# A change to a kernel

A Trainium2 kernel in raw Bass. Each change is traced through the code before it is run; then its result is given, and at the end why.

## The inputs

From the reference program:

~~~python
kernel_name = 'mk_gnn_preln_d2_gnn_r64_0ac7a0'
~~~

The reference program's inputs, by name, type and shape:

~~~text
x: float32 [10000, 512]
src: int32 [5000]
dst: int32 [5000]
edge_type_8: int32 [5000]
edge_weight: float32 [5000]
L0_gnn_basis0: float32 [4, 512, 512]
L0_gnn_comp0: float32 [8, 4]
L0_gnn_bias0: float32 [512]
L0_gnn_loop0: float32 [512, 512]
L0_gnn_basis1: float32 [4, 512, 512]
L0_gnn_comp1: float32 [8, 4]
L0_gnn_bias1: float32 [512]
L0_gnn_loop1: float32 [512, 512]
L1_gnn_W: float32 [512, 512]
L1_gnn_b: float32 [512]
~~~

## The kernel

This version passes the check below. Parts that the changes do not touch are left out, as marked.

~~~python
from contextlib import ExitStack
import concourse.bass as bass
from concourse import mybir
P = 128
ALU = mybir.AluOpType
ACT = mybir.ActivationFunctionType
F32 = mybir.dt.float32
F16 = mybir.dt.float16
I32 = mybir.dt.int32
AX_X = mybir.AxisListType.X
EPS = 1e-5
SCALE = 64.0
def wait(eng, sem, value):
    if not isinstance(value, int) or value > 0:
        eng.wait_ge(sem, value)
def inside(t, count):
    return not isinstance(t, int) or 0 <= t < count
def steps(eng, tiles, unroll, lead, step, tail=0, before_last=None, after_last=None):
    for k in range(-lead, unroll):
        step(0, k)
    with eng.Fori(1, tiles // unroll - 1) as i:
        for k in range(unroll):
            step(i, k)
    for k in range(unroll + tail):
        if before_last is not None and k < unroll:
            before_last(k - unroll)
        step(tiles // unroll - 1, k)
        if after_last is not None and k < unroll:
            after_last(k - unroll)
def ahead_of(step, lead, at_once=0):
    def run(k):
        if k == at_once - lead:
            for j in range(-lead, k):
                step(0, j)
        if k >= at_once - lead:
            step(0, k)
    return run
class NodePass:
    def __init__(self, number, tile0, evac0, norm0=None, ln0=None, unit0=None, unroll=8, ahead=4):
        self.number, self.tile0, self.evac0 = number, tile0, evac0
        self.norm0, self.ln0, self.unit0, self.unroll = norm0, ln0, unit0, unroll
        self.ahead = ahead
    def set_rings(self, x, x_in, x_before, other, other_in, results, stored, stores_before):
        self.x, self.x_in, self.x_before = x, x_in, x_before
        self.other, self.other_in = other, other_in
        self.results, self.stored, self.stores_before = results, stored, stores_before
class EdgePass:
    def __init__(self, number, tile0, evac0, norm0, ln0=None, unit0=None):
        self.number, self.tile0, self.evac0 = number, tile0, evac0
        self.norm0, self.ln0, self.unit0 = norm0, ln0, unit0
def gnn_kernel(nc, x, src, dst, etype, weight, basis0, comp0, bias0, loop0,
               basis1, comp1, bias1, loop1, w2t, bias2, out):
    N, D = x.shape
    E = src.shape[0]
    R, B = comp0.shape
    KC = D // P
    NT = 80
    NP = N // NT
    GT = 2
    U = 8
    XS, OS = 4, 2
    EC = 40
    EP = E // EC
    ET = -(-((E + R * (P - 1)) // P) // U) * U
    GS, MS = 4, 4
    LEAD = 6
    WIDE = D + 4
    ROWS = N + P
    FULL = NP // 16 * 16
    BLOCKS = R * KC
    ZS = 4
    assert NP * NT == N and EP * EC == E and NP <= P and EP <= P and ET == 48 and R == NT // U - 2 and B == 4
    acc1 = nc.dram_tensor("acc1", (ROWS, D), F32, kind="Internal").ap()
    acc2 = nc.dram_tensor("acc2", (ROWS, WIDE), F32, kind="Internal").ap()
    acc3 = nc.dram_tensor("acc3", (ROWS, D), F32, kind="Internal").ap()
    A = NodePass(0, 0, 0, norm0=0, ln0=0, unit0=0)
    Bp = EdgePass(0, NT, 0, norm0=NT, ln0=NT, unit0=NT // GT)
    C = NodePass(1, NT + ET, NT)
    Dp = EdgePass(1, 2 * NT + ET, ET, norm0=NT + ET)
    Fp = EdgePass(2, 2 * NT + 2 * ET, 2 * NT, norm0=NT + 2 * ET, ln0=NT + ET, unit0=NT // GT + ET)
    Z = NodePass(2, 2 * NT + 3 * ET, 2 * NT + ET, norm0=NT + 3 * ET, ln0=NT + 2 * ET, unit0=NT // GT + 2 * ET,
                 unroll=2 * U, ahead=6)
    with ExitStack() as ctx:
        def sb(name, shape, dt):
            return ctx.enter_context(nc.sbuf_tensor(name, shape, dt))
        def psum(name, shape):
            return ctx.enter_context(nc.psum_tensor(name, shape, F32))
        def sem(name):
            return ctx.enter_context(nc.semaphore(name))
        rel_w = sb("rel_w", [P, R * 2 * KC * D], F16)
        node_w = [sb(f"node_w{n}", [P, 2, KC, D], F16) for n in range(2)]
        basis = sb("basis", [P, B, KC, D], F32)
        combined = sb("combined", [P, 2, D], F32)
        comp = [sb(f"comp{n}", [P, R * B], F32) for n in range(2)]
        bias = [sb(f"bias{n}", [P, D], F32) for n in range(3)]
        bias_rows = basis[:, 1, 0:2, :]
        xring = sb("xring", [P, XS, GT, WIDE], F32)
        gring = sb("gring", [P, XS, GT, D], F32)
        oring = sb("oring", [P, OS, GT, WIDE], F32)
        scaled_bias = basis[:, 0, :, :]
        edge_ring = sb("edge_ring", [P, (GS + MS) * WIDE], F32)
        rows = edge_ring[:, 0:GS * WIDE].rearrange("p (s d) -> p s d", s=GS)
        msgs = edge_ring[:, GS * WIDE:(GS + MS) * WIDE].rearrange("p (s d) -> p s d", s=MS)
        mix = sb("mix", [P, 2, P], F32)
        index_now = sb("index_now", [P, U, 2], I32)
        act = sb("act", [P, 2, D], F32)
        actT = sb("actT", [P, 2, 2, D], F16)
        stats = sb("stats", [P, U, 6], F32)
        moments = sb("moments", [P, U, 2], F32)
        std = sb("std", [P, U], F32)
        rstd = sb("rstd", [P, U], F32)
        nmean = sb("nmean", [P, U], F32)
        eps = sb("eps", [P, 1], F32)
        same = sb("same", [P, ET, P], F16)
        rec = sb("rec", [P, 4, ET], F32)
        index = sb("index", [P, ET, 2], I32)
        tile_rel = sb("tile_rel", [P, ET], I32)
# ... lines 118 to 120 left out
        before = oring[:, 1, 1, 0:P]
# ... lines 122 to 140 left out
        def over_rel_w(slots, width):
            found = []
            for _ in range(slots):
                a = taken[0]
                taken[0] = a + 2 * GT * width
                found.append(rel_w[:, a:a + 2 * GT * width].bitcast(F32).rearrange("p (g d) -> p g d", g=GT))
            return found
# ... lines 148 to 154 left out
        psT = psum("psT", [P, 2, D])
        psZ = psum("psZ", [P, ZS, D])
        psS = psum("psS", [P, 2, D])
# ... lines 158 to 192 left out
        rel_free = sem("rel_free")
# ... lines 194 to 201 left out
        dis_put = sem("dis_put")
        gathered = [sem(f"gathered{s}") for s in range(GS)]
        index_put = sem("index_put")
        pool_turn = sem("pool_turn")
        added = sem("added")
        stat = sem("stat")
        moment = sem("moment")
        deviation = sem("deviation")
        inverse = sem("inverse")
        inverse_d = sem("inverse_d")
        shift = sem("shift")
        normed = sem("normed")
        mixed = sem("mixed")
        turned = sem("turned")
        hi_done = sem("hi_done")
        lo_done = sem("lo_done")
        product = sem("product")
        evac_v = sem("evac_v")
        evac_s = sem("evac_s")
        bias_row = sem("bias_row")
# ... lines 222 to 232 left out
        PARTS = ((0, FULL), (FULL, NP))
        CH = 5
        CHUNKS = EC // CH
        PICK_END = CHUNKS - A.ahead + 1
# ... lines 237 to 241 left out
        SG = 3
# ... lines 243 to 281 left out
            def load(ring, arrived, table, width, i, s):
                for a, b in PARTS:
                    source = table[a:b, bass.ds((i * len(ring) + s) * (GT * width), GT * width)]
                    sp.dma_start(ring[s][a:b, :, 0:width], source.rearrange("p (g d) -> p g d", g=GT))\
                      .then_inc(arrived[s], 16)
            def store(pp, table, width, i, s):
                n = s % len(pp.results)
                for a, b in PARTS:
                    target = table[a:b, bass.ds((i * len(pp.x) + s) * (GT * width), GT * width)]
                    sp.dma_start(target.rearrange("p (g d) -> p g d", g=GT), pp.results[n][a:b, :, 0:width])\
                      .then_inc(pp.stored[n], 16)
            def hold(condition, value):
                sp.wait_ge(condition, value)
                if not isinstance(value, int):
                    sp.sem_inc(sp_turn, 1)
# ... lines 297 to 299 left out
                def turn(i, s, more):
                    if more:
                        release(i * slots + s)
                        load_group(i + 1, s)
                    done(i * slots + s)
                    store_group(i, s)
# ... lines 306 to 311 left out
            def store_a(i, s):
                store(A, acc1_nodes, D, i, s)
                for a, b in PARTS:
                    target = acc3_nodes[a:b, bass.ds((i * XS + s) * (GT * D), GT * D)]
                    sp.dma_start(target.rearrange("p (g d) -> p g d", g=GT),
                                 zeros[a:b, 0:D].unsqueeze(1).to_broadcast([b - a, GT, D])).then_inc(tables_zeroed, 16)
            def load_a(i, s):
                load(A.x, A.x_in, x_nodes, D, i, s)
            def load_third_matrix():
                sp.wait_ge(split_lo, 1 + KC)
                sp.dma_start(raw[0], w2t.rearrange("(c p) d -> p c d", p=P)).then_inc(loops_in[2], 16)
# ... lines 323 to 344 left out
            def load_c_table(i, s):
                load(C.x, C.x_in, acc1_nodes, D, i, s)
            def load_c_other(i, s):
                load(C.other, C.other_in, x_nodes, D, i, s)
            def load_c(i, s):
                load_c_table(i, s)
                load_c_other(i, s)
# ... lines 352 to 360 left out
            def done_c(q):
                hold(dis_put, q + 1)
                hold(evac_v, C.evac0 + GT * q + GT)
            def release_c(q):
                hold(turned, C.tile0 + GT * q + GT)
                hold(evac_v, C.evac0 + GT * q + GT)
            node_pass(C, load_c, release_c, lambda i, s: store(C, acc2_nodes, WIDE, i, s), done_c)
            def load_z_table(i, s):
                load(Z.x, Z.x_in, acc2_nodes, WIDE, i, s)
            def load_z_other(i, s):
                load(Z.other, Z.other_in, acc3_nodes, D, i, s)
            def load_z(i, s):
                load_z_table(i, s)
                load_z_other(i, s)
# ... lines 375 to 383 left out
            def done_z(q):
                hold(finished, GT * q + GT)
# ... lines 386 to 392 left out
        def _(pool):
# ... lines 394 to 407 left out
            pool.wait_ge(pool_const, 7)
            def hold(condition, value):
                pool.wait_ge(condition, value)
                if not isinstance(value, int):
                    pool.sem_inc(pool_turn, 1)
            def edge_steps(ep, table, width, sums, sum_width, ready):
                def step(i, k):
                    g = i * U + k + LEAD
                    if inside(g, ET):
                        s = (k + LEAD) % GS
                        pool.tensor_copy(index_now[:, (k + LEAD) % U, :], index[:, bass.ds(g, 1), :]
                                         .rearrange("p a b -> p (a b)")).then_inc(index_put, 1)
                        hold(index_put, ep.number * ET + g + 1)
                        if not isinstance(g, int) or g >= GS:
                            hold(normed, ep.norm0 + g - GS + 1)
                            hold(mixed, ep.number * ET + g - GS + 1)
                        pool.indirect_dma_start(
                            rows[:, s, 0:width], None, table,
                            bass.IndirectOffsetOnAxis(ap=index_now[:, (k + LEAD) % U, 0:1], axis=0))\
                            .then_inc(gathered[s], 16)
                    t = i * U + k
                    if inside(t, ET):
                        if ep is Fp:
                            hold(evac_v, ep.evac0 + t + 1)
                        else:
                            hold(evac_s, ep.evac0 + t + 1)
                        if isinstance(t, int) and t == 0:
                            ready()
                        else:
                            hold(added, 16 * (ep.number * ET + t))
                        pool.indirect_dma_start(
                            sums, bass.IndirectOffsetOnAxis(ap=index_now[:, k % U, 1:2], axis=0),
                            msgs[:, k % MS, 0:sum_width], None, compute_op=ALU.add).then_inc(added, 16)
# ... lines 441 to 443 left out
            def combine(layer, i, k):
# ... lines 445 to 452 left out
                if k in low_at[layer]:
# ... lines 454 to 456 left out
                    pool.tensor_tensor(rel_w[:, bass.ds(at + (KC + kc) * D, D)], combined[:, kc % 2, :],
                                       rel_w[:, bass.ds(at + kc * D, D)], ALU.subtract).then_inc(rel_free, 1)
            def compare(i, k):
                if k in (3, 6):
                    h = (k - 3) // 3
                    n = 2 * (i - 1) + h
                    hold(same_done, n + 1)
                    pool.tensor_tensor(low[h], same[:, bass.ds(SG * n, SG), :],
                                       earlier.unsqueeze(1).to_broadcast([P, SG, P]), ALU.mult)\
                        .then_inc(lower_done, 1)
                if k in (0, 3):
                    h = k // 3
                    dst = rec[:, 1, bass.ds(SG * (2 * (i - 1) + h), SG)].unsqueeze(2).to_broadcast([P, SG, P])
                    pool.tensor_tensor(diag[h], ident[:, :].unsqueeze(1).to_broadcast([P, SG, P]), dst, ALU.mult)\
                        .then_inc(spread, 1)
# ... lines 472 to 476 left out
            def ready_b():
                pool.wait_ge(tables_zeroed, 16 * (3 + 2 * NT // GT))
                for s in range(OS):
                    pool.wait_ge(stored[s], 32 * (NT // GT // OS))
            steps(pool, ET, U, LEAD, edge_steps(Bp, x, D, acc1, D, ready_b))
            def step_c(i, k):
                a = i * U + k + 2
                if k % GT == 0 and inside(a, NT):
# ... lines 485 to 496 left out
            def ready_d():
                pool.wait_ge(message_ends, 1)
                for s in range(OS):
                    pool.wait_ge(stored[s], 32 * 2 * (NT // GT // OS))
# ... lines 501 to 523 left out
        def _(sc):
            def split_high_of_matrix(n, chunks, done_with):
                sc.wait_ge(loops_in[n], 16)
                wait(sc, product, done_with)
                sc.activation(node_w[n % 2][:, 0, chunks, :], raw[n % 2][:, chunks, :], ACT.Copy, scale=SCALE)\
                  .then_inc(split_hi, 1)
# ... lines 530 to 534 left out
            def std_unit(pp, n, col, width):
                per = width
                sc.wait_ge(moment, pp.ln0 + per * n + per)
                sc.activation(std[:, col:col + width], moments[:, col:col + width, 1], ACT.Sqrt,
                              bias=eps[:, 0:1]).then_inc(deviation, 1)
            def split_high(pp, t, k):
                sc.wait_ge(turned, pp.tile0 + t + 1)
                wait(sc, product, pp.tile0 + t - 1)
                sc.activation(actT[:, k % 2, 0, :], psT[:, k % 2, :], ACT.Relu if pp is C else ACT.Copy)\
                  .then_inc(hi_done, 1)
            def hold(condition, value):
                sc.wait_ge(condition, value)
                sc.sem_inc(act_turn, 1)
            def scale_bases(layer, i, kc):
                n = BLOCKS * layer + (i - 1) * KC + kc
                if kc == 0:
                    sc.wait_ge(basis_in[layer], 16 * B * (KC if layer else 1))
                hold(rel_summed, n + 1)
                for h in range(2):
                    sc.activation(term[kc % 2][h], basis[:, 2 * h, kc, :], ACT.Copy,
                                  scale=comp[layer][:, bass.ds((i - 1) * B + 2 * h, 1)]).then_inc(bases_scaled, 1)
            def round_block(layer, i, kc):
                n = BLOCKS * layer + (i - 1) * KC + kc
                hold(rel_summed, n + 3)
                sc.activation(rel_w[:, bass.ds((i - 1) * (2 * KC * D) + kc * D, D)], combined[:, kc % 2, :], ACT.Copy)\
                  .then_inc(rel_high, 1)
            def node_step(pp, i, k):
# ... lines 562 to 565 left out
                if pp.ln0 is not None and inside(a, NT):
                    c = (k + 2) % U
                    q, j = (k + 2) % pp.unroll // GT, k % GT
                    if j == 0:
                        sc.wait_ge(shift, pp.unit0 + i * (pp.unroll // GT) + (k + 2) // GT + 1)
                    wait(sc, turned, pp.tile0 + a - 1)
                    sc.activation(act[:, c % 2, :], pp.x[q][:, j, 0:D], ACT.Relu,
                                  scale=rstd[:, c:c + 1], bias=nmean[:, c:c + 1]).then_inc(normed, 1)
                    if pp is Z:
                        if not isinstance(a, int) or a >= 4:
                            sc.wait_ge(g_biased, NT // GT + a - 3)
                        sc.activation(scaled_bias[:, c % 4, :], bias[2][:, :], ACT.Copy,
                                      scale=pp.x[q][:, j, D:D + 1]).then_inc(bias_scaled, 1)
                if pp is Z and inside(t - 2, NT):
                    q, j = (k - 2) % pp.unroll // GT, k % GT
                    sc.wait_ge(evac_v, pp.evac0 + t - 1)
                    o = pp.results[q % len(pp.results)][:, j, 0:D]
                    sc.activation(o, o, ACT.Relu, scale=pp.x[q][:, j, D:D + 1]).then_inc(rectified, 1)
                if pp is A and isinstance(i, int) and i == 0 and 0 <= k - (U - KC) + 1 < KC:
                    split_high_of_matrix(1, slice(k - (U - KC) + 1, k - (U - KC) + 2), 0)
# ... lines 586 to 594 left out
            def edge_step(ep, i, k):
                h = i * U + k + 1
                if inside(h, ET):
                    split_high(ep, h, k + 1)
                b = i * U + k + 2
                if inside(b, ET):
                    c = (k + 2) % U
                    s = c % GS
                    wait(sc, turned, ep.tile0 + b - 1)
                    if ep.ln0 is not None:
                        sc.wait_ge(shift, ep.unit0 + b + 1)
                        sc.activation(act[:, c % 2, :], rows[:, s, 0:D], ACT.Relu,
                                      scale=rstd[:, c:c + 1], bias=nmean[:, c:c + 1]).then_inc(normed, 1)
                    else:
                        sc.wait_ge(gathered[s], 16 * (ep.number * ET // GS + i * (U // GS) + (k + 2) // GS + 1))
                        sc.activation(act[:, c % 2, :], rows[:, s, 0:D], ACT.Relu).then_inc(normed, 1)
                a = i * U + k + 3
                if ep.ln0 is not None and inside(a, ET):
                    std_unit(ep, a, (k + 3) % U, 1)
                if ep is Bp and isinstance(i, int) and i == 0 and 0 <= k < KC:
                    split_high_of_matrix(2, slice(k, k + 1), A.tile0 + NT)
                if ep is Bp and isinstance(i, int) and i > 0 and k == 1:
                    sc.wait_ge(deg_added, 1 + CHUNKS)
                    sc.activation(dis[:, :], dis[:, :], ACT.Sqrt).then_inc(deg_std, 1)
                if ep is Fp and isinstance(i, int) and i == 0 and k >= 0:
                    sc.wait_ge(product, Fp.tile0)
                    sc.activation(over_w[k], zeros[96:P, 0:1].to_broadcast([P - 96, piece]), ACT.Copy)\
                      .then_inc(ring_cleared, 1)
                t = i * U + k - 1
                if ep is not Fp and inside(t, ET):
                    sc.wait_ge(product, ep.tile0 + t + 1)
                    wait(sc, added, 16 * (ep.number * ET + t - MS + 1))
                    sc.activation(msgs[:, (k - 1) % MS, 0:D], psZ[:, (k - 1) % ZS, :], ACT.Copy, scale=1.0 / SCALE)\
                      .then_inc(evac_s, 1)
            sc.wait_ge(comp_scaled, 2)
            step_a, step_b, step_c, step_d, step_f, step_z = (
                lambda i, k, step=step, pp=pp: step(pp, i, k)
                for step, pp in ((node_step, A), (edge_step, Bp), (node_step, C), (edge_step, Dp),
                                 (edge_step, Fp), (node_step, Z)))
            steps(sc, NT, U, A.ahead, step_a, after_last=ahead_of(step_b, 3))
            steps(sc, ET, U, 0, step_b, tail=1)
            sc.wait_ge(added, 16 * ET)
            steps(sc, NT, U, 1, step_c, after_last=ahead_of(step_d, 3))
            steps(sc, ET, U, 0, step_d, tail=1)
            steps(sc, ET, U, 3, step_f, after_last=ahead_of(step_z, Z.ahead, Z.ahead - 3))
            steps(sc, NT, Z.unroll, 0, step_z, tail=2)
        @block.vector
        def _(v):
            done = [0]
            def link(ins):
                done[0] += 1
                ins.then_inc(setup, 1)
                v.wait_ge(setup, done[0])
# ... lines 648 to 655 left out
            def split_low_of_matrix(n, chunks, halves_done):
                v.wait_ge(split_hi, halves_done)
                m = n % 2
                v.scalar_tensor_tensor(out=node_w[m][:, 1, chunks, :].rearrange("p c d -> p (c d)"),
                                       in0=raw[m][:, chunks, :].rearrange("p c d -> p (c d)"), scalar=SCALE,
                                       in1=node_w[m][:, 0, chunks, :].rearrange("p c d -> p (c d)"),
                                       op0=ALU.mult, op1=ALU.subtract).then_inc(split_lo, 1)
            v.wait_ge(edges_in, 64)
            link(v.tensor_copy(edge_f[0:EP, :, :], edge_i[0:EP, :, :]))
# ... lines 665 to 696 left out
            def pick(n):
                wait(v, picked_used, n - 1)
                v.tensor_tensor(hotR[n % 2][:, :, 3, :], iota[0:EP, 0:ET].unsqueeze(1).to_broadcast([EP, CH, ET]),
                                place[0:EP, 1, n * CH:(n + 1) * CH].unsqueeze(2).to_broadcast([EP, CH, ET]),
# ... lines 701 to 709 left out
            def take_records():
                v.wait_ge(picked_used, CHUNKS)
                link(v.tensor_copy(rec[:, :, :].rearrange("p f t -> p (f t)"), psS[:, 0, 0:4 * ET]))
                link(v.tensor_scalar(flag[:, 0, :], rec[:, 3, :], -1.0, 1.0, ALU.mult, ALU.add))
                v.scalar_tensor_tensor(out=rec[:, 1, :], in0=flag[:, 0, :], scalar=spare[:, 0:1],
                                       in1=rec[:, 1, :], op0=ALU.mult, op1=ALU.add).then_inc(recorded, 1)
                link(v.tensor_copy(index[:, :, 0], rec[:, 0, :]))
            def compare(i, k):
                if k in (2, 5):
                    h = (k - 2) // 3
                    n = 2 * (i - 1) + h
                    v.wait_ge(spread_pe, n + 1)
                    v.tensor_tensor(same[:, bass.ds(SG * n, SG), :],
                                    psS[:, h, 0:SG * P].rearrange("p (t j) -> p t j", t=SG),
                                    rec[:, 1, bass.ds(SG * n, SG)].unsqueeze(2).to_broadcast([P, SG, P]),
                                    ALU.is_equal).then_inc(same_done, 1)
                if k in (4, 7):
                    h = (k - 4) // 3
                    n = 2 * (i - 1) + h
                    v.wait_ge(lower_done, n + 1)
                    v.sem_inc(dve_turn, 1)
                    v.tensor_reduce(flag[:, 1, bass.ds(SG * n, SG)], low[h], AX_X, ALU.add).then_inc(counted, 1)
            def finish_index():
                v.wait_ge(counted, ET // SG)
                link(v.tensor_scalar(flag[:, 1, :], flag[:, 1, :], 0.5, None, ALU.is_gt))
                link(v.tensor_scalar(flag[:, 2, :], rec[:, 1, :], spare[:, 0:1], None, ALU.subtract))
                link(v.tensor_tensor(flag[:, 2, :], flag[:, 2, :], flag[:, 1, :], ALU.mult))
                link(v.tensor_tensor(flag[:, 2, :], rec[:, 1, :], flag[:, 2, :], ALU.subtract))
                v.tensor_copy(index[:, :, 1], flag[:, 2, :]).then_inc(graph_ready, 1)
# ... lines 739 to 773 left out
            def add_bases(layer, i, kc):
                n = BLOCKS * layer + (i - 1) * KC + kc
                for h in range(2):
                    v.wait_ge(bases_scaled, 2 * n + h + 1)
                    v.scalar_tensor_tensor(out=term[kc % 2][h], in0=basis[:, 2 * h + 1, kc, :],
                                           scalar=comp[layer][:, bass.ds((i - 1) * B + 2 * h + 1, 1)],
                                           in1=term[kc % 2][h], op0=ALU.mult, op1=ALU.add).then_inc(bases_added, 1)
            def tile_moments(pp, t, c):
                v.wait_ge(stat, pp.ln0 + t + 1)
                if not isinstance(t, int):
                    v.sem_inc(dve_turn, 1)
                v.bn_aggr(moments[:, c, :], stats[:, c, :]).then_inc(moment, 1)
            def scale_of(pp, unit, c, w):
                v.wait_ge(deviation, pp.unit0 + unit + 1)
                v.reciprocal(rstd[:, c:c + w], std[:, c:c + w]).then_inc(inverse, 1)
            def shift_of(pp, unit, c, w, degrees=None):
                v.wait_ge(inverse, pp.unit0 + unit + 1)
                if degrees is not None:
                    v.tensor_tensor(rstd[:, c:c + w], rstd[:, c:c + w], degrees, ALU.mult).then_inc(inverse_d, 1)
                    v.wait_ge(inverse_d, unit + 1)
                v.scalar_tensor_tensor(out=nmean[:, c:c + w], in0=moments[:, c:c + w, 0], scalar=-1.0,
                                       in1=rstd[:, c:c + w], op0=ALU.mult, op1=ALU.mult).then_inc(shift, 1)
            def split_lower(pp, t, k):
                v.wait_ge(hi_done, pp.tile0 + t + 1)
                s = k % 2
                if pp is C:
                    ins = v.scalar_tensor_tensor(out=actT[:, s, 1, :], in0=psT[:, s, :], scalar=0.0,
                                                 in1=actT[:, s, 0, :], op0=ALU.max, op1=ALU.subtract)
                else:
                    ins = v.tensor_tensor(actT[:, s, 1, :], psT[:, s, :], actT[:, s, 0, :], ALU.subtract)
                ins.then_inc(lo_done, 1)
            def node_step(pp, i, k):
# ... lines 806 to 812 left out
                if layernorm and inside(t + pp.ahead, NT):
                    q, j = (k + pp.ahead) % pp.unroll // GT, k % GT
                    if j == 0:
                        v.wait_ge(pp.x_in[q], 32 * (pp.x_before + i + (k + pp.ahead) // pp.unroll + 1))
                    v.bn_stats(stats[:, (k + pp.ahead) % U, :], pp.x[q][:, j, 0:D]).then_inc(stat, 1)
                if new_unit:
                    shift_of(pp, unit, e % U, GT,
# ... lines 820 to 825 left out
                if inside(t - 1, NT):
                    q, j = (k - 1) % pp.unroll // GT, (k - 1) % GT
                    slots = len(pp.results)
                    if j == 0:
                        wait(v, pp.stored[q % slots], 32 * (pp.stores_before + i * (len(pp.x) // slots)
                                                            + (k - 1) // GT // slots))
                    v.wait_ge(product, pp.tile0 + t)
                    if pp is A:
                        addend = bias[0][:, :]
                    else:
                        addend = pp.other[q][:, j, :]
                        v.wait_ge(g_biased, i * (U // GT) + (k - 1) // GT + 1 if pp is C else NT // GT + t)
                    v.scalar_tensor_tensor(out=pp.results[q % slots][:, j, 0:D], in0=psZ[:, (k - 1) % ZS, :],
                                           scalar=1.0 / SCALE, in1=addend,
                                           op0=ALU.mult, op1=ALU.add).then_inc(evac_v, 1)
                if pp is A and isinstance(i, int) and i == 0:
                    if k + A.ahead < CHUNKS:
# ... lines 843 to 853 left out
                    compare(i, k)
            def edge_step(ep, i, k):
                layernorm = ep.ln0 is not None
                a = i * U + k + 3
                b = i * U + k + 2
                c = (k + 2) % U
                s = c % GS
                if layernorm and inside(b, ET):
                    scale_of(ep, b, c, 1)
                if layernorm and inside(a, ET):
                    v.wait_ge(gathered[(k + 3) % GS],
                              16 * (ep.number * ET // GS + i * (U // GS) + (k + 3) // GS + 1))
                    v.bn_stats(stats[:, (k + 3) % U, :], rows[:, (k + 3) % GS, 0:D]).then_inc(stat, 1)
                if layernorm and inside(b, ET):
                    shift_of(ep, b, c, 1)
                h = i * U + k + 1
                if inside(h, ET):
                    split_lower(ep, h, k + 1)
                if layernorm and inside(a, ET):
                    tile_moments(ep, a, (k + 3) % U)
                if inside(b, ET):
                    wait(v, turned, ep.tile0 + b - 1)
                    if ep is Fp:
                        v.tensor_scalar(mix[:, c % 2, :], same[:, bass.ds(b, 1), :].rearrange("p a j -> p (a j)"),
                                        rows[:, s, D:D + 1], rec[:, 3, bass.ds(b, 1)], ALU.mult, ALU.mult)\
                         .then_inc(mixed, 1)
                    else:
                        v.tensor_scalar(mix[:, c % 2, :], same[:, bass.ds(b, 1), :].rearrange("p a j -> p (a j)"),
                                        rec[:, 2, bass.ds(b, 1)], None, ALU.mult).then_inc(mixed, 1)
                if ep is Bp and isinstance(i, int) and i == 0 and 0 <= k < KC:
                    split_low_of_matrix(2, slice(k, k + 1), 1 + KC + k + 1)
                if ep is Bp and not isinstance(i, int):
                    count_degrees(i, k)
                if ep is Bp and isinstance(i, int) and i > 0 and k == 3:
                    v.wait_ge(deg_std, 1)
                    v.reciprocal(dis[:, :], dis[:, :]).then_inc(graph_ready, 1)
                if ep is Fp:
                    t = i * U + k - 1
                    if inside(t, ET):
                        v.wait_ge(product, ep.tile0 + t + 1)
                        wait(v, added, 16 * (ep.number * ET + t - MS + 1))
                        v.wait_ge(bias_row, t + 1)
                        v.scalar_tensor_tensor(out=msgs[:, (k - 1) % MS, 0:D], in0=psZ[:, (k - 1) % ZS, :],
                                               scalar=1.0 / SCALE, in1=bias_rows[:, (k - 1) % 2, :],
                                               op0=ALU.mult, op1=ALU.add).then_inc(evac_v, 1)
                    if inside(h, ET):
                        v.wait_ge(turned, ep.tile0 + h + 1)
                        wait(v, evac_v, ep.evac0 + h - 1 if not isinstance(h, int) or h >= 2 else 0)
                        v.tensor_scalar(bias_rows[:, (k + 1) % 2, :], bias[2][:, :], psS[:, (k + 1) % 2, 0:1], None,
                                        ALU.mult).then_inc(bias_row, 1)
            step_a, step_b, step_c, step_d, step_f, step_z = (
                lambda i, k, step=step, pp=pp: step(pp, i, k)
                for step, pp in ((node_step, A), (edge_step, Bp), (node_step, C), (edge_step, Dp),
                                 (edge_step, Fp), (node_step, Z)))
            steps(v, NT, U, A.ahead, step_a, tail=1, after_last=ahead_of(step_b, 3))
            v.memset(msgs[:, :, D:WIDE], 0.0).then_inc(message_ends, 1)
            v.wait_ge(split_lo, 1 + KC)
            steps(v, ET, U, 0, step_b)
            steps(v, NT, U, 1, step_c, tail=1, after_last=ahead_of(step_d, 3))
            steps(v, ET, U, 0, step_d)
            steps(v, ET, U, 3, step_f, tail=1, after_last=ahead_of(step_z, Z.ahead, Z.ahead - 3))
            steps(v, NT, Z.unroll, 0, step_z, tail=1)
        @block.tensor
        def _(pe):
# ... lines 918 to 922 left out
            def pick(n):
                pe.wait_ge(picked, 3 * n + 3)
                for c in range(CH):
                    last = pe.matmul(psS[:, 0, 0:4 * ET], hotJ[n % 2][:, c, :],
                                     hotR[n % 2][:, c, :, :].rearrange("p f t -> p (f t)"),
                                     start=(n == 0 and c == 0), stop=(n == CHUNKS - 1 and c == CH - 1))
                last.then_inc(picked_used, 1)
            def multiply(pp, t, k, weights):
                pe.wait_ge(lo_done, pp.tile0 + t + 1)
                s = k % 2
                for c in range(KC):
                    for part, half in ((0, 0), (0, 1), (1, 0)):
                        last = pe.matmul(psZ[:, k % ZS, :], actT[:, s, part, c * P:(c + 1) * P], weights(half, c),
                                         start=(c == 0 and part == 0 and half == 0), stop=(c == KC - 1 and part == 1))
                last.then_inc(product, 1)
            def slot_free(pp, t, evacuated):
                if not isinstance(t, int) or t >= ZS:
                    pe.wait_ge(evacuated, pp.evac0 + t - ZS + 1)
                elif pp in last_evacuation:
                    before, count = last_evacuation[pp]
                    pe.wait_ge(before, count - ZS + 1 + t)
            last_evacuation = {Bp: (evac_v, A.evac0 + NT), C: (evac_s, Bp.evac0 + ET), Dp: (evac_v, C.evac0 + NT),
                               Fp: (evac_s, Dp.evac0 + ET), Z: (evac_v, Fp.evac0 + ET)}
            def turn_slot_free(pp, t):
                wait(pe, lo_done, pp.tile0 + t - 1)
            def node_step(pp, i, k, w):
                a = i * pp.unroll + k + 1
                if inside(a, NT):
# ... lines 951 to 956 left out
                    else:
                        pe.wait_ge(normed, pp.norm0 + a + 1)
                        source = act[:, c % 2, :]
                    turn_slot_free(pp, a)
                    for n in range(KC):
                        last = pe.transpose(psT[:, c % 2, n * P:(n + 1) * P], source[:, n * P:(n + 1) * P], ident[:, :])
                    last.then_inc(turned, 1)
                t = i * pp.unroll + k
                if inside(t, NT):
# ... lines 966 to 969 left out
                if pp is A and not isinstance(i, int) and k in (1, 4):
                    h = (k - 1) // 3
                    pe.wait_ge(spread, 2 * (i - 1) + h + 1)
                    pe.matmul(psS[:, h, 0:SG * P], ones[:, :], diag[h].rearrange("p t j -> p (t j)"),
                              start=True, stop=True).then_inc(spread_pe, 1)
            def edge_step(ep, i, k):
                if ep is Bp and not isinstance(i, int) and k in (4, 7):
                    h = (k - 4) // 3
                    pe.wait_ge(deg_hot, 6 * (2 * (i - 1) + h + 1))
                    for c in range(CH):
                        last = pe.matmul(psS[:, h, 0:NT], hotQ[h][:, c, :], hotT[h][:, c, :],
                                         start=(c == 0), stop=(c == CH - 1))
                    last.then_inc(deg_used, 1)
                a = i * U + k + 1
                if inside(a, ET):
                    c = (k + 1) % U
                    pe.wait_ge(normed, ep.norm0 + a + 1)
                    pe.wait_ge(mixed, ep.number * ET + a + 1)
                    turn_slot_free(ep, a)
                    for n in range(KC):
                        last = pe.matmul(psT[:, c % 2, n * P:(n + 1) * P], act[:, c % 2, n * P:(n + 1) * P],
                                         mix[:, c % 2, :], start=True, stop=True)
                    if ep is Fp:
                        wait(pe, bias_row, a - 1)
                        last = pe.matmul(psS[:, c % 2, 0:1], mix[:, c % 2, :], ones[:, 0:1],
                                         start=True, stop=True)
                    last.then_inc(turned, 1)
                t = i * U + k
                if inside(t, ET):
                    if ep is Fp:
                        weights = lambda half, c: node_w[0][:, half, c, :]
                    else:
                        r = pe.value_load(tile_rel[0:1, bass.ds(t, 1)], min_val=0, max_val=R - 1)
                        weights = lambda half, c: rel_w[:, bass.ds(r * (2 * KC * D) + (half * KC + c) * D, D)]
                    slot_free(ep, t, evac_v if ep is Fp else evac_s)
                    multiply(ep, t, k, weights)
# ... lines 1006 to 1015 left out
            steps(pe, NT, U, 1, step_a, before_last=ahead_of(step_b, 1))
            pe.wait_ge(rel_free, BLOCKS + 2)
            pe.wait_ge(graph_ready, 1)
            steps(pe, ET, U, 0, step_b)
            pe.wait_ge(split_lo, 1 + KC)
            steps(pe, NT, U, 1, step_c, before_last=ahead_of(step_d, 1))
            pe.wait_ge(rel_free, 2 * BLOCKS + 2)
            steps(pe, ET, U, 0, step_d)
            pe.wait_ge(split_lo, 1 + 2 * KC)
            steps(pe, ET, U, 1, step_f, before_last=ahead_of(step_z, 1))
            steps(pe, NT, Z.unroll, 0, step_z)
def kernel(x, src, dst, edge_type_8, edge_weight, L0_gnn_basis0, L0_gnn_comp0, L0_gnn_bias0, L0_gnn_loop0,
# ... lines 1028 to 1037 left out
    for name, a in inputs:
        a = np.ascontiguousarray(a)
        arrays[f"in_{name}"] = a
        args.append(nc.dram_tensor(f"in_{name}", a.shape, mybir.dt.from_np(a.dtype), kind="ExternalInput").ap())
    out = nc.dram_tensor("out_x", tuple(x.shape), F32, kind="ExternalOutput").ap()
# ... lines 1043 to 1046 left out
~~~

## The check

Each version is built for the chip and then run in the instruction-level simulator with its race detector on. The run must end, and the outputs must be finite and agree with the reference within bounds. A version can fail by a data race, a semaphore race, a deadlock, NaN or inf, wrong values, a read of memory that it has not written, or a refusal by the build. The simulator fills memory that was never written with NaN and refuses most reads of bytes that still belong to an earlier tile.

## Change 1, to the kernel above

~~~diff
--- before.py
+++ after.py
@@ -63,7 +63,7 @@
     EP = E // EC
     ET = -(-((E + R * (P - 1)) // P) // U) * U
     GS, MS = 4, 4
-    LEAD = 6
+    LEAD = 7
     WIDE = D + 4
     ROWS = N + P
     FULL = NP // 16 * 16
@@ -93,7 +93,7 @@
         combined = sb("combined", [P, 2, D], F32)
         comp = [sb(f"comp{n}", [P, R * B], F32) for n in range(2)]
         bias = [sb(f"bias{n}", [P, D], F32) for n in range(3)]
-        bias_rows = basis[:, 1, 0:2, :]
+        bias_rows = basis[:, 1, :, :]
         xring = sb("xring", [P, XS, GT, WIDE], F32)
         gring = sb("gring", [P, XS, GT, D], F32)
         oring = sb("oring", [P, OS, GT, WIDE], F32)
@@ -105,12 +105,14 @@
         index_now = sb("index_now", [P, U, 2], I32)
         act = sb("act", [P, 2, D], F32)
         actT = sb("actT", [P, 2, 2, D], F16)
+        parted = combined[:, :, :].bitcast(F16).rearrange("p s (h d) -> p s h d", h=2)
         stats = sb("stats", [P, U, 6], F32)
         moments = sb("moments", [P, U, 2], F32)
         std = sb("std", [P, U], F32)
         rstd = sb("rstd", [P, U], F32)
         nmean = sb("nmean", [P, U], F32)
         eps = sb("eps", [P, 1], F32)
+        weight_sum = sb("weight_sum", [P, 2], F32)
         same = sb("same", [P, ET, P], F16)
         rec = sb("rec", [P, 4, ET], F32)
         index = sb("index", [P, ET, 2], I32)
@@ -211,6 +213,9 @@
         inverse_d = sem("inverse_d")
         shift = sem("shift")
         normed = sem("normed")
+        summed = sem("summed")
+        rows_hi = sem("rows_hi")
+        rows_lo = sem("rows_lo")
         mixed = sem("mixed")
         turned = sem("turned")
         hi_done = sem("hi_done")
@@ -420,7 +425,9 @@
                         hold(index_put, ep.number * ET + g + 1)
                         if not isinstance(g, int) or g >= GS:
                             hold(normed, ep.norm0 + g - GS + 1)
-                            hold(mixed, ep.number * ET + g - GS + 1)
+                            if ep is Fp:
+                                hold(rows_lo, ep.number * ET + g - GS + 1)
+                                hold(mixed, g - GS + 1)
                         pool.indirect_dma_start(
                             rows[:, s, 0:width], None, table,
                             bass.IndirectOffsetOnAxis(ap=index_now[:, (k + LEAD) % U, 0:1], axis=0))\
@@ -596,21 +603,45 @@
                 h = i * U + k + 1
                 if inside(h, ET):
                     split_high(ep, h, k + 1)
+                if ep is Fp and inside(h, ET):
+                    if not isinstance(h, int) or h >= 2:
+                        sc.wait_ge(bias_row, h - 1)
+                    sc.activation(weight_sum[:, (k + 1) % 2:(k + 1) % 2 + 1], psS[:, (k + 1) % 2, 0:1], ACT.Copy)\
+                      .then_inc(summed, 1)
+                held = hold if not isinstance(i, int) else sc.wait_ge
                 b = i * U + k + 2
                 if inside(b, ET):
-                    c = (k + 2) % U
+                    c = k % 2
+                    if isinstance(b, int) and b < 2 and ep is not Fp:
+                        sc.wait_ge(rel_free, (ep.number + 1) * BLOCKS + 2)
+                    held(turned, ep.tile0 + b - 1)
+                    held(normed, ep.norm0 + b + 1)
+                    weight = rows[:, (k + 2) % GS, D:D + 1] if ep is Fp else rec[:, 2, bass.ds(b, 1)]
+                    sc.activation(parted[:, c, 0, :], act[:, c, :], ACT.Copy, scale=weight).then_inc(rows_hi, 1)
+                n = i * U + k + 3
+                if inside(n, ET):
+                    c = (k + 3) % U
                     s = c % GS
-                    wait(sc, turned, ep.tile0 + b - 1)
+                    if isinstance(n, int) and n < 2 and ep is Bp:
+                        sc.wait_ge(turned, ep.tile0 + n - 1)
+                    else:
+                        sc.wait_ge(rows_lo, ep.number * ET + n - 1)
                     if ep.ln0 is not None:
-                        sc.wait_ge(shift, ep.unit0 + b + 1)
+                        sc.wait_ge(shift, ep.unit0 + n + 1)
                         sc.activation(act[:, c % 2, :], rows[:, s, 0:D], ACT.Relu,
                                       scale=rstd[:, c:c + 1], bias=nmean[:, c:c + 1]).then_inc(normed, 1)
                     else:
-                        sc.wait_ge(gathered[s], 16 * (ep.number * ET // GS + i * (U // GS) + (k + 2) // GS + 1))
+                        sc.wait_ge(gathered[s], 16 * (ep.number * ET // GS + i * (U // GS) + (k + 3) // GS + 1))
                         sc.activation(act[:, c % 2, :], rows[:, s, 0:D], ACT.Relu).then_inc(normed, 1)
-                a = i * U + k + 3
+                a = i * U + k + 4
                 if ep.ln0 is not None and inside(a, ET):
-                    std_unit(ep, a, (k + 3) % U, 1)
+                    std_unit(ep, a, (k + 4) % U, 1)
+                if ep is Fp and inside(h, ET):
+                    if not isinstance(h, int) or h >= 4:
+                        sc.wait_ge(evac_v, ep.evac0 + h - 3)
+                    held(summed, h + 1)
+                    sc.activation(bias_rows[:, (k + 1) % 4, :], bias[2][:, :], ACT.Copy,
+                                  scale=weight_sum[:, (k + 1) % 2:(k + 1) % 2 + 1]).then_inc(bias_row, 1)
                 if ep is Bp and isinstance(i, int) and i == 0 and 0 <= k < KC:
                     split_high_of_matrix(2, slice(k, k + 1), A.tile0 + NT)
                 if ep is Bp and isinstance(i, int) and i > 0 and k == 1:
@@ -631,12 +662,12 @@
                 lambda i, k, step=step, pp=pp: step(pp, i, k)
                 for step, pp in ((node_step, A), (edge_step, Bp), (node_step, C), (edge_step, Dp),
                                  (edge_step, Fp), (node_step, Z)))
-            steps(sc, NT, U, A.ahead, step_a, after_last=ahead_of(step_b, 3))
+            steps(sc, NT, U, A.ahead, step_a, after_last=ahead_of(step_b, 4))
             steps(sc, ET, U, 0, step_b, tail=1)
             sc.wait_ge(added, 16 * ET)
-            steps(sc, NT, U, 1, step_c, after_last=ahead_of(step_d, 3))
+            steps(sc, NT, U, 1, step_c, after_last=ahead_of(step_d, 4))
             steps(sc, ET, U, 0, step_d, tail=1)
-            steps(sc, ET, U, 3, step_f, after_last=ahead_of(step_z, Z.ahead, Z.ahead - 3))
+            steps(sc, ET, U, 4, step_f, after_last=ahead_of(step_z, Z.ahead, Z.ahead - 4))
             steps(sc, NT, Z.unroll, 0, step_z, tail=2)
         @block.vector
         def _(v):
@@ -854,32 +885,33 @@
                     compare(i, k)
             def edge_step(ep, i, k):
                 layernorm = ep.ln0 is not None
-                a = i * U + k + 3
-                b = i * U + k + 2
-                c = (k + 2) % U
-                s = c % GS
-                if layernorm and inside(b, ET):
-                    scale_of(ep, b, c, 1)
+                a = i * U + k + 4
+                n = i * U + k + 3
+                if layernorm and inside(n, ET):
+                    scale_of(ep, n, (k + 3) % U, 1)
                 if layernorm and inside(a, ET):
-                    v.wait_ge(gathered[(k + 3) % GS],
-                              16 * (ep.number * ET // GS + i * (U // GS) + (k + 3) // GS + 1))
-                    v.bn_stats(stats[:, (k + 3) % U, :], rows[:, (k + 3) % GS, 0:D]).then_inc(stat, 1)
-                if layernorm and inside(b, ET):
-                    shift_of(ep, b, c, 1)
+                    v.wait_ge(gathered[(k + 4) % GS],
+                              16 * (ep.number * ET // GS + i * (U // GS) + (k + 4) // GS + 1))
+                    v.bn_stats(stats[:, (k + 4) % U, :], rows[:, (k + 4) % GS, 0:D]).then_inc(stat, 1)
+                if layernorm and inside(n, ET):
+                    shift_of(ep, n, (k + 3) % U, 1)
                 h = i * U + k + 1
                 if inside(h, ET):
                     split_lower(ep, h, k + 1)
                 if layernorm and inside(a, ET):
-                    tile_moments(ep, a, (k + 3) % U)
+                    tile_moments(ep, a, (k + 4) % U)
+                b = i * U + k + 2
                 if inside(b, ET):
+                    c = k % 2
+                    weight = rows[:, (k + 2) % GS, D:D + 1] if ep is Fp else rec[:, 2, bass.ds(b, 1)]
+                    v.wait_ge(rows_hi, ep.number * ET + b + 1)
+                    v.scalar_tensor_tensor(out=parted[:, c, 1, :], in0=act[:, c, :], scalar=weight,
+                                           in1=parted[:, c, 0, :], op0=ALU.mult, op1=ALU.subtract)\
+                     .then_inc(rows_lo, 1)
+                if ep is Fp and inside(b, ET):
                     wait(v, turned, ep.tile0 + b - 1)
-                    if ep is Fp:
-                        v.tensor_scalar(mix[:, c % 2, :], same[:, bass.ds(b, 1), :].rearrange("p a j -> p (a j)"),
-                                        rows[:, s, D:D + 1], rec[:, 3, bass.ds(b, 1)], ALU.mult, ALU.mult)\
-                         .then_inc(mixed, 1)
-                    else:
-                        v.tensor_scalar(mix[:, c % 2, :], same[:, bass.ds(b, 1), :].rearrange("p a j -> p (a j)"),
-                                        rec[:, 2, bass.ds(b, 1)], None, ALU.mult).then_inc(mixed, 1)
+                    v.tensor_scalar(mix[:, c % 2, :], same[:, bass.ds(b, 1), :].rearrange("p a j -> p (a j)"),
+                                    rows[:, (k + 2) % GS, D:D + 1], None, ALU.mult).then_inc(mixed, 1)
                 if ep is Bp and isinstance(i, int) and i == 0 and 0 <= k < KC:
                     split_low_of_matrix(2, slice(k, k + 1), 1 + KC + k + 1)
                 if ep is Bp and not isinstance(i, int):
@@ -894,24 +926,19 @@
                         wait(v, added, 16 * (ep.number * ET + t - MS + 1))
                         v.wait_ge(bias_row, t + 1)
                         v.scalar_tensor_tensor(out=msgs[:, (k - 1) % MS, 0:D], in0=psZ[:, (k - 1) % ZS, :],
-                                               scalar=1.0 / SCALE, in1=bias_rows[:, (k - 1) % 2, :],
+                                               scalar=1.0 / SCALE, in1=bias_rows[:, (k - 1) % 4, :],
                                                op0=ALU.mult, op1=ALU.add).then_inc(evac_v, 1)
-                    if inside(h, ET):
-                        v.wait_ge(turned, ep.tile0 + h + 1)
-                        wait(v, evac_v, ep.evac0 + h - 1 if not isinstance(h, int) or h >= 2 else 0)
-                        v.tensor_scalar(bias_rows[:, (k + 1) % 2, :], bias[2][:, :], psS[:, (k + 1) % 2, 0:1], None,
-                                        ALU.mult).then_inc(bias_row, 1)
             step_a, step_b, step_c, step_d, step_f, step_z = (
                 lambda i, k, step=step, pp=pp: step(pp, i, k)
                 for step, pp in ((node_step, A), (edge_step, Bp), (node_step, C), (edge_step, Dp),
                                  (edge_step, Fp), (node_step, Z)))
-            steps(v, NT, U, A.ahead, step_a, tail=1, after_last=ahead_of(step_b, 3))
+            steps(v, NT, U, A.ahead, step_a, tail=1, after_last=ahead_of(step_b, 4))
             v.memset(msgs[:, :, D:WIDE], 0.0).then_inc(message_ends, 1)
             v.wait_ge(split_lo, 1 + KC)
             steps(v, ET, U, 0, step_b)
-            steps(v, NT, U, 1, step_c, tail=1, after_last=ahead_of(step_d, 3))
+            steps(v, NT, U, 1, step_c, tail=1, after_last=ahead_of(step_d, 4))
             steps(v, ET, U, 0, step_d)
-            steps(v, ET, U, 3, step_f, tail=1, after_last=ahead_of(step_z, Z.ahead, Z.ahead - 3))
+            steps(v, ET, U, 4, step_f, tail=1, after_last=ahead_of(step_z, Z.ahead, Z.ahead - 4))
             steps(v, NT, Z.unroll, 0, step_z, tail=1)
         @block.tensor
         def _(pe):
@@ -983,14 +1010,17 @@
                 a = i * U + k + 1
                 if inside(a, ET):
                     c = (k + 1) % U
-                    pe.wait_ge(normed, ep.norm0 + a + 1)
-                    pe.wait_ge(mixed, ep.number * ET + a + 1)
+                    pe.wait_ge(rows_lo, ep.number * ET + a + 1)
                     turn_slot_free(ep, a)
+                    equal = same[:, bass.ds(a, 1), :].rearrange("p a j -> p (a j)")
                     for n in range(KC):
-                        last = pe.matmul(psT[:, c % 2, n * P:(n + 1) * P], act[:, c % 2, n * P:(n + 1) * P],
-                                         mix[:, c % 2, :], start=True, stop=True)
+                        for part in range(2):
+                            last = pe.matmul(psT[:, c % 2, n * P:(n + 1) * P],
+                                             parted[:, c % 2, part, n * P:(n + 1) * P], equal,
+                                             start=(part == 0), stop=(part == 1))
                     if ep is Fp:
-                        wait(pe, bias_row, a - 1)
+                        pe.wait_ge(mixed, a + 1)
+                        wait(pe, summed, a - 1)
                         last = pe.matmul(psS[:, c % 2, 0:1], mix[:, c % 2, :], ones[:, 0:1],
                                          start=True, stop=True)
                     last.then_inc(turned, 1)
~~~

### Trace

1. The diff, hunk by hunk.
- `LEAD` goes 6→7: it moves Pool gathers and `index_now` slots.
- `bias_rows` grows from 2 to 4 slots of `basis[:,1]`.
- `parted` is an F16 view of `combined`; `weight_sum` is [P,2].
- New semaphores: `summed`, `rows_hi`, `rows_lo`.
- Pool gather: the `mixed` wait goes for Bp and Dp; Fp waits on `rows_lo` and `mixed`.
- Scalar `edge_step`: `summed`, `rows_hi`, `normed` one tile earlier, `std_unit` at +4, and `bias_row` moved here.
- Scalar and Vector leads go 3→4.
- Vector `edge_step`: stats at +4, scale and shift at +3, `rows_lo`; `mix` only in Fp, without `rec[:,3]`.
- PE turn: `parted` times `same`, two F16 parts; `mixed` and `summed` only in Fp.

2. Shapes and legality. `scaled_bias[:, c % 4]` already indexes four chunks of `basis[:,0]`, so KC is at least 4. `psT`, `psZ` and `psS` hold 2+4+2 rows of D fp32, which fills eight 2 KiB banks at D=512, so KC=4 and four bias slots fit. `combined` is [P,2,512] F32, or [P,2,2,512] F16. Turn operands are both F16, output fp32 in one bank. The space added is 8 bytes. Legal as printed.

3. Does `parted` overwrite live `combined`? Pool's subtract reads `combined` and increments `rel_free`. For b<2 the line `sc.wait_ge(rel_free, (ep.number + 1) * BLOCKS + 2)` is the threshold PE already uses before multiplying, 34 and then 66. In the other direction, layer 1's combine follows Pool's Bp scatter 47, which waited for `evac_s` 48, hence product 128 and every Bp turn. Part of `combine` is left out. The printed waits order both directions.

4. Slots of `parted` and `act`. For b=0, 1 and 20 in Bp, `held(turned, ep.tile0 + b - 1)` gives 79, 80 and 99, so the turn of tile b-2 has finished. `act` slot n%2 waits for `rows_lo` n-1, the Vector read of n-2, and that itself waited for the Scalar read. Bp n=0 waits turned 79, which covers A tile 78 in slot 0; n=1 waits 80. Z waits on `turned`, and each Fp turn waited on `rows_lo`. No overlap.

5. Is each new read ordered after its writer? PE reads `same`, written on Vector before the Vector instruction that raises `rows_lo`. Scalar reads `rec[:,2]`, recorded by Vector early in A, and has passed turned 79, which came through `lo_done`. `bias[2]`'s load wait is in lines left out, though Vector read it in Fp before. The product is split into hi and its residual; 0/1 weights keep it close to fp32.

6. Can dropping `rec[:,3]` change values? `flag[:,0]` is 1 - `rec[3]` and adds `spare` to `rec[1]`, so unoccupied slots carry a spare destination. `same` compares destinations, so a pad does not mix into a real row. Only spare accumulator rows change.

7. Fp bias and `psS`. Tile h is read after `split_high` waited turned h+1. PE for a waits `summed` a-1, so the two-bank rotation holds. `weight_sum` waits `bias_row` h-1, which covers h-2. `bias_rows` slot h%4 waits `evac_v` h-3, which covers h-4. `held(summed, h+1)` covers the same-engine read after write. Each reuse has its wait.

8. Deadlock, Bp entry. Scalar and Vector run `step_b(0,-4)` after A step k=4 of group 9, and -3 to -1 after k=5 to 7. A's tile 79 statistics come at k=3 and its `normed` at k=5, so counts keep order: Bp `stat` 0 at k=4, `normed` 0 after k=5. `rows_hi` 0 follows k=6, as does `rows_lo` 0. PE calls `step_b(0,-1)` before A step 7 and needs only `rows_lo` 1. Lines of `node_step` around `compare`, which may hold `finish_index`, are left out. No cycle shows.

9. Deadlock, Fp, and Z entry. Pool step t gathers t+7 and needs `rows_lo` and `mixed` of t+3, from Vector step t+1. That step evacuates t after needing scatters only through t-4. Its `bn_stats` needs gather t+5, issued at Pool step t-2. For the end, Fp `normed` 47 is at k=4 and `ahead_of(step_z, 6, 2)` starts after k=4, catching up -6, -5, -4. Fp's counts come first.

10. Gather slots of `rows`. In Bp and Dp the last readers are `bn_stats` and `normed`, and `hold(normed, ...)` covers both, the former through `shift`. In Fp `rows_lo` covers the Scalar and Vector weight reads and `mixed` the `mix` read. The removed `mixed` wait guarded nothing in Bp and Dp.

11. `index_now` with LEAD 7. Step t writes `index_now[:, (k + LEAD) % U, :]`, both columns, for g=t+7, which is slot (t-1)%8. Scatter t reads `index_now[:, k % U, 1:2]`. What happens to scatter t-1's offsets?
- t=0: g=7, slot 7, fresh.
- t=1: g=8 writes slot 0. Scatter 0, reading slot 0, was issued at the end of step 0. The wait for its completion, `hold(added, 16 * (ep.number * ET + t))` = 16 in Bp, stands later in step 1, after the copy.
- t=20: g=27 writes slot 3; scatter 19 reads slot 3; `added` has been awaited only through scatter 18.
- t=40: g=47 writes slot 7, read by scatter 39. After that there are no gathers.

12. Does any other wait order that pair? In Bp, before the copy at step t the last completed wait on scatters is 16*(t-1), inside step t-1, and at t=1 there is none. The `normed` wait comes after the copy and does not depend on scatter t-1. With LEAD 6 the copy hit slot (t-2)%8, whose scatter had been awaited at step t-1, so the old distance was the largest covered by a completion wait.

13. Could Pool's queue order close it? The Trainium skill's GPSIMD page says consecutive Pool instructions are no barrier between the Q7 cores, and its DMA page has a pair of those cores generate SWDGE descriptors. A core with no share left may start the copy on its own 16 partitions while those two still read offsets. Whether the detector charges the offset read to Pool's issue or to the DMA is not printed; in the first case it could count as ordered.

14. Weighing. Steps 3 to 10 show ordered reuse and no cycle. The one unordered pair on printed lines is the copy into slot (t-1)%8 against scatter t-1, first met at t=1 of Bp and repeated for 40 tiles of each edge pass. The forecast is a data race on `index_now`, with real doubt over how offset reads are charged.

Verdict before the run: it fails with a data race (chance of passing: 45 in 100).

### Result

The version failed with a data race.

~~~text
RaceCondition: Single-core race (core 0)
WRITE(index_now) without proper synchronization with prior op READ(index_now) that updates added to 16, but this WRITE only waited on added >= 0.
Prior Instruction I-1177 :  PL DMACopy out=[dt.float32@acc1_set:[[512, 10128], [1, 512]]] in=[dt.float32@edge_ring_set+2064:[[4128, 128], [1, 512]], dt.int32@index_now_set+1:[[16, 128], [1, 1]], R[Pool_last_index_1175]] queue=qPoolDynamic mode=Copy oob_is_err=True cce_op=AluOpType.add single_packet=False ant_dge_precooked=False  update:S[added]+=16
Current Instruction I-1178 :  PL TensorCopy out=[dt.int32@index_now_set:[[16, 128], [1, 2]]] in=[dt.int32@index_set+16:[[96, 128], [1, 2]]]  update:S[index_put]++1
~~~

## Trying a fix

Step 11 found it: the scatter I-1177 reads `index_now` slot 0, and I-1178 copies `index` tile 8 (offset 16) there, having waited only for `added >= 0`. A repair can keep the scatter wait ahead of slot reuse; restoring `LEAD = 6` does so for every edge pass.

~~~diff
--- before.py
+++ after.py
@@ -64,5 +64,5 @@
     ET = -(-((E + R * (P - 1)) // P) // U) * U
     GS, MS = 4, 4
-    LEAD = 7
+    LEAD = 6
     WIDE = D + 4
     ROWS = N + P
~~~

At step t the copy takes slot (t-2)%8, whose scatter step t-1 awaited through `added`. Gather t+6 needs `normed` of tile t+2, and in Fp its `rows_lo` and `mixed`, which Scalar and Vector reach by step t. Vector's statistics need gather t+4, issued at Pool step t-2, so no cycle appears. No space is added. The risk is a second fault hidden after this early race, in the new semaphores or left-out overlays; passing looks likelier than not. Chance of passing: 73 in 100.

The patched version passed the check.

The run confirms that `LEAD = 6` removes the race; no chip run was made. The patch cures it, giving up the seven-tile gather distance. It takes back the `LEAD` hunk alone, so the change's other hunks passed together, and the race came from that one line. The forecast's "whose scatter step t-1 awaited through `added`" is false at t=1 of Dp, where step 0 ran `ready()`. Scatter 47 of Bp is covered there by Scalar's `sc.wait_ge(added, 16 * ET)`, reached through `normed`. For Fp this rests on left-out lines.

## Why change 1 failed

The deciding rule comes from the message: a scatter's read of its offsets lasts until its `added` increment. Before the change, a wait that Pool had already passed covered the slot's last scatter when the copy was issued. A chip run was not made, but harm is possible: the Trainium skill's GPSIMD page says consecutive Pool instructions are no barrier between Q7 cores, and its DMA page has a pair of cores build the descriptors.

The trace in hindsight. Steps 11 and 12 decided it: the pair at t=1 is the reported one, for the right cause.

Step 10 is false for Dp: "In Bp and Dp the last readers are `bn_stats` and `normed`". Dp has no `ln0`, so it runs no `bn_stats` and has no `shift`; its last reader is the Scalar `act` write, which `normed` covers directly.

Step 11's "t=0: g=7, slot 7, fresh" holds for Bp only: in Dp and Fp slot 7 last served tile 47 of the pass before. Step 12's "whose scatter had been awaited at step t-1" is false at t=1 of Dp, as in the forecast for the patch.

Step 13's doubt is settled: the message ties the offset read to the DMA and `added`, so Pool order does not close it. Step 8's "needs only `rows_lo` 1" is short: through `turn_slot_free`, PE's `step_b(0,-1)` also waits for `lo_done` 79. Steps 3, 5 and 8 leaned partly on left-out lines; the patched version ran to the end, so no deadlock stood behind the race with `LEAD = 6`.

To carry over. When a lookahead grows over a ring shared with an indirect DMA's offsets, compute which slot the new copy overwrites and check that a wait already passed covers the completion of that slot's last DMA, not only its issue.
